# A change to a kernel

A Trainium2 kernel in raw Bass. Each change is traced through the code before it is run; then its result is given, and at the end why.

## The inputs

From the reference program:

~~~python
kernel_name = 'mk_flamingo_gated_d1_seqx_r4_81cfc3'
~~~

The reference program's inputs, by name, type and shape:

~~~text
x: float32 [16, 256, 512]
ctx_2048: float32 [16, 256, 512]
g_xattn: float32 [1]
g_ffn: float32 [1]
L0_xattn_Wi: float32 [1536, 16]
L0_xattn_bi: float32 [16]
L0_xattn_Wf: float32 [1536, 16]
L0_xattn_bf: float32 [16]
L0_xattn_ln_scale: float32 [512]
L0_ffn_input_ids: int32 [4, 256]
L0_ffn_gate_w: float32 [16, 512]
L0_ffn_gate_b: float32 [16]
L0_ffn_W1: float32 [16, 352, 512]
L0_ffn_W3: float32 [16, 352, 512]
L0_ffn_W2: float32 [16, 512, 352]
L0_ffn_Ws1: float32 [352, 512]
L0_ffn_Ws3: float32 [352, 512]
L0_ffn_Ws2: float32 [512, 352]
~~~

## The kernel

This version passes the check below. Parts that the changes do not touch are left out, as marked.

~~~python
from collections import namedtuple
from contextlib import ExitStack
import numpy as np
import concourse.bass as bass
from concourse import mybir
F32 = mybir.dt.float32
F32R = mybir.dt.float32r
BF16 = mybir.dt.bfloat16
U32 = mybir.dt.uint32
ACT = mybir.ActivationFunctionType
ALU = mybir.AluOpType
AX = mybir.AxisListType
P = 128
B, S, D = 16, 256, 512
NH, DH = 16, 32
NT = B * S // P
DC = D // P
E, FI, CAP = 16, 352, 256
# ... lines 19 to 22 left out
ROW = D + E
# ... lines 24 to 28 left out
class Chain:
    def __init__(self, eng, sem):
        self.eng, self.sem, self.n, self.base = eng, sem, 0, 0
    def link(self, ins):
        self.n += 1
        ins.then_inc(self.sem, 1)
        self.eng.wait_ge(self.sem, self.base + self.n)
# ... lines 36 to 41 left out
class Pools:
    def __init__(self, nc, ctx):
        self.nc, self.ctx = nc, ctx
    def sb(self, name, shape, dt=F32):
        return self.ctx.enter_context(self.nc.sbuf_tensor(name, shape, dt))
    def ps(self, name, shape, dt=F32):
        return self.ctx.enter_context(self.nc.psum_tensor(name, shape, dt))
    def sem(self, name):
        return self.ctx.enter_context(self.nc.semaphore(name))
def load_rows(eng, g, d, p, s):
    eng.dma_start(g.xres[:, bass.ds(4 * p, 4), :],
                  d.x[bass.ds(2 * p, 2)].rearrange("b (t p) d -> p (b t) d", p=P)).then_inc(g.x_in[s], 16)
def setup_stage(nc, g, d):
    with ExitStack() as ctx:
        a = Pools(nc, ctx)
        wkv = a.sb("wkv", [P, 2, DC, 2 * NH])
        loaded, const, ch = map(a.sem, ("s0_loaded", "s0_const", "s0_chain"))
# ... lines 59 to 101 left out
def norm_project_stage(nc, g, d):
    tag = "g"
    PAIRS = B // 2
    with ExitStack() as ctx:
# ... lines 106 to 109 left out
        xn = a.sb(tag + "xn", [P, 2, 4, D])
        part = [a.sb(f"{tag}part{k}", [P, S]) for k in range(2)]
        xT = [a.sb(f"{tag}xT{k}", [P, DC, S]) for k in range(2)]
        psT = [a.ps(f"{tag}psT{k}", [P, DC, S]) for k in range(2)]
        psG = [a.ps(f"{tag}psG{k}", [P, 512]) for k in range(2)]
        psF = [a.ps(f"{tag}psF{k}", [P, 512]) for k in range(2)]
        chain, var_ready, rs_ready, xn_ready, turned, xt_ready, projected, part_ready, folded, kept = map(
            a.sem, [f"{tag}_{n}" for n in ("chain", "var_ready", "rs_ready", "xn_ready", "turned", "xt_ready",
# ... lines 118 to 121 left out
        c_in = [a.sem(f"{tag}_c_in{k}") for k in range(2)]
        stored = [a.sem(f"{tag}_stored{k}") for k in range(2)]
        emptied = a.sem("g_emptied")
        later_in = a.sem("g_later_in")
# ... lines 126 to 140 left out
        def _(sp):
            def load_x(p, s):
                load_rows(sp, g, d, p, s)
            def store(p):
                for k in range(2):
                    sp.wait_ge(kept, 2 * p + k + 1)
                    for w in range(2):
                        sp.dma_start(d.gt[w, bass.ds(2 * p + k, 1)].rearrange("b h t -> (b h) t"),
                                     gst[k][w * NH:(w + 1) * NH, :]).then_inc(stored[k], 16)
# ... lines 150 to 152 left out
            later = [
                (g.wr[:, :, 0:E], d.gate_wT.rearrange("(c p) n -> p c n", p=P)),
                (g.coef[:, :], d.ln_scale.to_broadcast([P, D])),
                (g.gate_b[:, :], d.gate_b.to_broadcast([P, E])),
# ... lines 157 to 163 left out
            with sp.Fori(0, (PAIRS - 4) // 2) as i:
                for q in range(2):
                    refill(2 * i + q + 2, q)
                    store(2 * i + q)
            for p in range(PAIRS - 4, PAIRS):
                store(p)
# ... lines 170 to 173 left out
        def _(dve):
# ... lines 175 to 187 left out
            def norm(i, r):
                p, s, t0 = 2 * i + r, r % 2, 4 * (2 * i + r)
                dve.wait_ge(rs_ready, p + 1)
                if r >= 2:
                    dve.wait_ge(turned, 2 * p - 2)
                for k in range(4):
                    last = nc.vector.tensor_scalar(xn[:, s, k, :], g.xres[:, bass.ds(t0 + k, 1), :].rearrange("p a d -> p (a d)"),
                                                   mv[:, s, k, 0:1], g.rs_stage[:, s, k:k + 1],
                                                   ALU.subtract, ALU.mult)
                last.then_inc(xn_ready, 1)
# ... lines 198 to 204 left out
        def _(pool):
            def step(i, r, is_last):
                p, s = 2 * i + r, r % 2
                pool.wait_ge(var_ready, p + 1)
                if r >= 2:
                    pool.wait_ge(xn_ready, p - 1)
# ... lines 211 to 213 left out
        def _(pe):
            def turn(i, r):
                p, s = 2 * i + r, r % 2
                pe.wait_ge(xn_ready, p + 1)
                for k in range(2):
                    if r >= 1:
                        pe.wait_ge(emptied, 2 * p + k - 1)
                    for c in range(DC):
                        for j in range(2):
                            last = nc.tensor.transpose(psT[k][:, c, j * P:(j + 1) * P],
                                                       xn[:, s, 2 * k + j, c * P:(c + 1) * P], g.ident[:, :])
                    last.then_inc(turned, 1)
            def project(i, r):
                p, s = 2 * i + r, r % 2
                for k in range(2):
                    n = 2 * p + k
                    pe.wait_ge(xt_ready, n + 1)
# ... lines 231 to 234 left out
                    for c in range(DC):
                        last = nc.tensor.matmul(psG[k][32 * c:32 * c + 32, 0:S], g.wg[:, c, :],
                                                xT[k][:, c, :], start=True, stop=False)
                    for c in range(DC):
                        last = nc.tensor.matmul(psG[k][32 * c:32 * c + 32, 0:S], g.wc[:, c, :], cT[s][:, k, c, :],
                                                start=False, stop=True)
                    last.then_inc(projected, 1)
# ... lines 242 to 250 left out
            def step(i, r, is_last):
                turn(i, r)
# ... lines 253 to 257 left out
        def _(act):
# ... lines 259 to 261 left out
            def copy(i, r):
                p = 2 * i + r
                for k in range(2):
                    n = 2 * p + k
                    act.wait_ge(turned, n + 1)
                    if r >= 1:
                        act.wait_ge(projected, n - 1)
                    nc.scalar.activation(xT[k][:, :, :], psT[k][:, :, :], ACT.Copy).then_inc(xt_ready, 1)
                    nc.scalar.activation(g.qT_all[:, bass.ds(n * DC, DC), :], psT[k][:, :, :],
                                         ACT.Copy).then_inc(emptied, 1)
            def sums(i, r):
                p = 2 * i + r
                for k in range(2):
                    n = 2 * p + k
                    act.wait_ge(projected, n + 1)
                    if r >= 1:
                        act.wait_ge(folded, n - 1)
                    nc.scalar.activation(part[k][:, :], psG[k][:, 0:S], ACT.Copy).then_inc(part_ready, 1)
            def keep(i, r):
                p = 2 * i + r
                for k in range(2):
# ... lines 283 to 286 left out
                    nc.scalar.activation(gst[k][:, :], psF[k][0:2 * NH, 0:S], ACT.Copy).then_inc(kept, 1)
# ... lines 288 to 304 left out
def gate_stage(nc, g, d):
    with ExitStack() as ctx:
# ... lines 307 to 311 left out
        am = a.sb("gam", [P, 2, 2, S])
# ... lines 313 to 318 left out
        chain, abs_ready, e_ready, exps_go, exps, ex_turned, saved = map(
            a.sem, ["gt_" + n for n in ("chain", "abs", "e", "exps_go", "exps", "ex_turned", "saved")])
        parts_ready, tanh_ready, part_made, rest_ready = map(a.sem, ("gt_parts", "gt_tanh", "gt_part_made", "gt_rest"))
        head_in = [a.sem(f"gt_head_in{k}") for k in range(2)]
        block = ctx.enter_context(nc.Block())
        @block.vector
        def _(dve):
# ... lines 326 to 339 left out
            for k in range(2):
                c.link(nc.vector.tensor_tensor_scan(F[:, k, :], ones[:, :], f[:, k, :], 0.0, ALU.mult, ALU.add))
                c.link(nc.vector.scalar_tensor_tensor(out=am[:, k, 0, :], in0=head[:, k, 0, :], scalar=g.bias[:, 0:1],
                                                      in1=F[:, k, :], op0=ALU.add, op1=ALU.subtract))
                c.link(nc.vector.tensor_tensor_scan(M[:, k, :], am[:, k, 0, :], am[:, k, 0, :], -3.0e38, ALU.max, ALU.max))
                nc.vector.tensor_scalar(am[:, k, 1, :], M[:, k, :], -1.0, None, ALU.mult)
                c.link(nc.vector.tensor_tensor(m[:, k, :], F[:, k, :], M[:, k, :], ALU.add))
                nc.vector.sem_inc(exps_go, 1)
                for q in range(3 if k == 1 else 0):
                    src = (am if q == 0 else rest)[:, k, :, :]
# ... lines 350 to 357 left out
        def _(act):
# ... lines 359 to 363 left out
            for k in range(2):
                act.wait_ge(exps_go, k + 1)
                nc.scalar.activation(ex[:, k, 0, :], am[:, k, 0, 0:P], ACT.Exp, bias=am[:, k, 1, P - 1:P])
                nc.scalar.activation(ex[:, k, 1, :], am[:, k, 1, P:S], ACT.Exp, bias=M[:, k, P - 1:P])
                nc.scalar.activation(ex[:, k, 2:4, :].rearrange("p a t -> p (a t)"), m[:, k, :], ACT.Exp,
                                     scale=-1.0).then_inc(exps, 1)
                for q in range(3 if k == 0 else 0):
                    if q > 0:
                        act.wait_ge(rest_ready, q)
                    nc.scalar.activation(parts[:, 0, :, q, :], (am if q == 0 else rest)[:, 0, :, :],
                                         ACT.Copy).then_inc(part_made, 1)
        @block.tensor
        def _(pe):
            for k in range(2):
                pe.wait_ge(exps, k + 1)
                for n, q in enumerate((0, 2, 3)):
                    last = nc.tensor.transpose(psE[k][:, n, :], ex[:, k, q, :], g.ident[:, :])
                last.then_inc(ex_turned, 1)
        @block.gpsimd
        def _(pool):
            nc.gpsimd.memset(g.aml[:, :, :], 1.0)
            nc.gpsimd.memset(g.amr[:, :, :], 1.0)
            for q in range(2):
                pool.wait_ge(part_made, q + 1)
                nc.gpsimd.tensor_tensor(rest[:, 0, :, :], (am if q == 0 else rest)[:, 0, :, :], parts[:, 0, :, q, :],
                                        ALU.subtract).then_inc(rest_ready, 1)
        @block.sync
        def _(sp):
            for k in range(2):
                sp.dma_start(head[:, k, :, :], d.gt.rearrange("w b h t -> (b h) w t")[k * P:(k + 1) * P]).then_inc(head_in[k], 16)
            for k in range(2):
                sp.wait_ge(exps, k + 1)
                sp.dma_start(d.em.rearrange("b h t -> (b h) t")[k * P:(k + 1) * P], ex[:, k, 1, :]).then_inc(saved, 16)
# ... lines 397 to 400 left out
                for w in range(2):
                    sp.dma_start(d.am[w].rearrange("q b h t -> (b h) q t")[k * P:(k + 1) * P], parts[:, k, w, :, :]).then_inc(saved, 16)
            sp.wait_ge(saved, 96)
def attention_stage(nc, g, d):
    with ExitStack() as ctx:
# ... lines 406 to 408 left out
        ctxs = [a.sb(f"ctxs{u}", [P, 2, D]) for u in range(2)]
# ... lines 410 to 425 left out
        (filled, emptied, v_ready, qk_done, c_done, inter_done, back_done, sq_ready, o_taken, red_done, ve_ready,
         x_done, t_ready, kk_ready, qsc_ready, state_zero, weights_set, y_ready, chain, pch, ach) = map(
            a.sem, ["at_" + n for n in (
# ... lines 429 to 431 left out
        ctx_in = [a.sem(f"at_ctx_in{u}") for u in range(2)]
        em_in = a.sem("at_em_in")
        kT_in = [a.sem(f"at_kT_in{u}") for u in range(2)]
        q_in = [a.sem(f"at_q_in{u}") for u in range(2)]
        am_in = [a.sem(f"at_am_in{c}") for c in range(2)]
        block = ctx.enter_context(nc.Block())
        R0, RPL, LOOPS = 3, 4, 7
        assert R0 + RPL * LOOPS + 1 == NT
# ... lines 440 to 463 left out
        def _(sp):
# ... lines 465 to 469 left out
            def load_em(b):
                for k in range(4):
                    src = d.em[bass.ds(b, 1)].rearrange("b (g k) t -> k b g t", k=4)[k]
                    sp.dma_start(emb[32 * k:32 * k + 32, :, :], src.broadcast_to([32, DC, P])).then_inc(em_in, 16)
            def load_decay(b, c):
                lo = 32 * c
                sp.dma_start(aml[lo + 3:lo + 6, :, :], d.am[0][:, bass.ds(b, 1), :, c * P:(c + 1) * P].rearrange(
                    "q b h t -> q (b h) t")).then_inc(am_in[c], 16)
                sp.dma_start(amr[lo:lo + 3, :, :], d.am[1][:, bass.ds(b, 1), :, c * P:(c + 1) * P].rearrange(
# ... lines 479 to 488 left out
            for b in range(1, B):
# ... lines 490 to 497 left out
                if b + 1 < B:
# ... lines 499 to 504 left out
        def _(pe):
# ... lines 506 to 584 left out
            def drain(i, r):
                pe.wait_ge(c_done, 4 * NT)
# ... lines 587 to 594 left out
        def _(act):
# ... lines 596 to 600 left out
            def keep_output(use, src):
                act.wait_ge(filled, use + 1)
                nc.scalar.activation(outT[:, :, :].rearrange("p c t -> p (c t)"), src[:, :], ACT.Copy).then_inc(emptied, 1)
            def keep_state(use, src):
                act.wait_ge(filled, use + 1)
                for k in range(4):
                    last = nc.scalar.activation(state[32 * k:32 * k + 32, :, k, :],
                                                src[32 * k:32 * k + 32, 0:DC * DH].rearrange("p (g e) -> p g e", e=DH),
                                                ACT.Copy, scale=SCALE)
# ... lines 610 to 651 left out
        def _(dve):
            c_ = Chain(dve, chain)
            def tm(kind, i, r):
                return g.tmE[:, kind, bass.ds(batch(i, r) * NH, NH)].rearrange("p (a h) -> p a h", a=2)
# ... lines 656 to 703 left out
        def _(pool):
# ... lines 705 to 762 left out
            def step(i, r, is_last):
# ... lines 764 to 766 left out
                elif not is_last:
# ... lines 768 to 782 left out
class Side:
    def __init__(self, pieces):
        self.pieces, self.ahead, self.over = pieces, -SLOTS, False
    def issue(self, slot, count):
        for _ in range(count):
            if self.over or slot < self.ahead:
                return
            try:
                self.ahead = next(self.pieces) or self.ahead
            except StopIteration:
                self.over = True
    def finish(self):
        while not self.over:
            self.issue(SLOTS * B, 1)
Unit = namedtuple("Unit", "q p wset slot shared rows out")
def mixture_stage(nc, g, d):
    with ExitStack() as ctx:
        a = Pools(nc, ctx)
        raw13 = a.sb("raw13", [P, DC, 2 * FI])
        raw2 = a.sb("raw2", [P, FC, D])
# ... lines 803 to 805 left out
        w2 = [[a.sb(f"w2{p}{k}", [P, FC, D], F32R) for p in "hl"] for k in range(2)]
        xrows = [a.sb(f"xrows{k}", [P, 2, ROW]) for k in range(2)]
        xs = [[a.sb(f"x{p}{k}", [P, DC, S], F32R) for p in "hl"] for k in range(2)]
        hs = [[a.sb(f"h{p}{k}", [P, FC, S], F32R) for p in "hl"] for k in range(2)]
        sg = a.sb("sg", [P, FC, S])
        ystage = a.sb("ystage", [P, 2, D])
        xn = a.sb("xnorm", [P, 4, D])
        eidx, sidx = a.sb("eidx", [P, 2 * E], U32), a.sb("sidx", [P, 2 * E], U32)
# ... lines 814 to 817 left out
        idx, gk, pk = [a.sb("rt_" + n, [P, 2, NT]) for n in ("idx", "gk", "pk")]
        chi, clo = [a.sb("rt_" + n, [P, 2 * NT]) for n in ("chi", "clo")]
        den = a.sb("rt_den", [P, NT])
        idh, idf, none = [a.sb("rt_" + n, [P, 2 * E]) for n in ("idh", "idf", "none")]
        width13, width2 = DC * 2 * FI, FC * D
        over13 = [nc.alloc_sbuf_tensor_at(f"over13{p}", [P, width13], F32, offset=at13 + 4 * width13 * (2 + n))
                  for n, p in enumerate("hl")]
        over2 = [nc.alloc_sbuf_tensor_at(f"over2{p}", [P, width2], F32, offset=at2 + 4 * width2 * (2 + n))
# ... lines 826 to 832 stand in the diff
        oh = f2h[:, 0:2 * D].rearrange("p (k t e) -> p k t e", k=2, e=E)
        pos = tile(f2h, 2 * D)
        tot, keep, upto = [f2l[:, k * D:(k + 1) * D].rearrange("p (e t) -> p e t", t=NT) for k in range(3)]
        topi = f2l[:, 0:8 * NT].bitcast(U32).rearrange("p (t e) -> p t e", e=8)
        picked = f13l[:, 0:2 * D].rearrange("p (k t e) -> p k t e", k=2, e=E)
        tmp = ab
        chosen = f13h[:, 4 * D:4 * D + D // 2].bitcast(BF16).rearrange("p (t e) -> p t e", e=E)
        over = f2l[:, 0:64 * 9].rearrange("p (n x) -> p n x", x=9)
        oh_lo = f2l[:, D:D + 64 * 16].bitcast(BF16).rearrange("p (n x) -> p n x", x=32)
        oh_hi = f2h[:, 2 * D:2 * D + 64 * 8].rearrange("p (n x) -> p n x", x=8)
        line = lambda t: t.rearrange("p k n -> p (k n)")
        left = [f.bitcast(BF16).rearrange("p (n v e j) -> p n v e j", v=4, e=E, j=2)
                for f in (line(xn[:, :, :]), f13h[:, 0:4 * D])]
        right = [f.bitcast(BF16).rearrange("p (n f x) -> p n f x", f=2, x=32)
                 for f in (line(ystage[:, :, :]), f13l[:, 2 * D:4 * D])]
        dense = tile(f13l, 2 * D)
        share = tile(f13l, 3 * D)
        psT = a.ps("psT", [P, DC, P])
        psH = [a.ps(f"psH{m}", [P, 2, S]) for m in range(FC)]
        psY = [a.ps(f"psY{j}", [P, D]) for j in range(2)]
        psR = a.ps("psR", [P, DC, P])
        psG = a.ps("psG", [P, 512])
        (turned, xh_ready, xl_ready, h_done, sg_ready, hh_done, hh_high, hl_ready, y_done, y_taken, wh13, wl13, wh2,
         wl2) = map(a.sem, ("turned", "xh_ready", "xl_ready", "h_done", "sg_ready", "hh_done", "hh_high", "hl_ready",
                            "y_done", "y_taken", "wh13", "wl13", "wh2", "wl2"))
        (var_ready, rs_ready, xn_ready, r_turned, xt_ready, projected, chain) = map(
            a.sem, ("var_ready", "rs_ready", "xn_ready", "r_turned", "xt_ready", "projected", "r_chain"))
        (abs_ready, e_ready, sp_ready, score_ready, chosen_ready, counted, gk_ready, lo_ready, right_ready, left_ready,
         inv_done, idf_ready, idx_turned, eidx_ready, dense_ready, routed, w_taken, pool_chain, hold) = map(
            a.sem, ("rt_abs", "rt_e", "rt_sp", "rt_score", "rt_chosen", "rt_counted", "rt_gk", "rt_lo", "rt_right",
                    "rt_left", "rt_inv", "rt_idf", "rt_idx_turned", "rt_eidx", "rt_dense", "routed", "w_taken", "rt_pool", "hold"))
        w_in = [a.sem(f"w_in{k}") for k in range(DC + 2)]
        rows_in = [a.sem(f"rows_in{k}") for k in range(2)]
# ... lines 866 to 871 stand in the diff
        rows_of = [P] * (FC - 1) + [FLAST]
        def early(q):
            return Unit(q, q % 2, 0, 0, True, 16 * (q // 2), 0)
        def expert(i, r):
            return Unit(B + 2 * i + r, r % 2, 2 * i + r + 1, (r + 1) % 2, False, 32 * i + 32 * (r // 2 + 1),
                        32 * i + 16 * r)
# ... lines 878 to 885 stand in the diff
                for s, _ in enumerate(gen):
                    side.issue(SLOTS * q + s, pieces(SLOTS * q + s))
            side.finish()
            for r in range(R0):
                list(step(expert(0, r - 1) if r > 0 else early(B - 1), expert(0, r), expert(0, r + 1)))
# ... lines 891 to 895 left out
        def _(sync):
# ... lines 897 to 909 left out
                sync.dma_start(raw2[:, 0:FC - 1, :], src[0:full, :].rearrange("(k p) n -> p k n", p=P)).then_inc(w_in[DC], 16)
                sync.dma_start(raw2[0:FLAST, FC - 1, :], src[full:FI, :]).then_inc(w_in[DC + 1], 16)
            def keep_rows(b):
# ... lines 913 to 935 stand in the diff
                load_rows(q)
                store(q - 5)
                if q == B - 2:
                    sync.wait_ge(dense_ready, 1)
                    sync.dma_start(d.xn[:, D:ROW].rearrange("(t p) e -> p t e", p=P), dense).then_inc(dense_out, 16)
            for b in range(B - 5, B - 2):
                store(b)
            load13(2)
            store(B - 2)
            for k in range(2, E + 1):
                if k < E:
                    load13(k + 1)
                load2(k)
                if k == 2:
                    store(B - 1)
            sync.wait_ge(out_done, 16 * B)
            for k in range(2):
                sync.wait_ge(y_out[k], 16 * E)
# ... lines 954 to 969 stand in the diff
                if m == 0 and v == 0:
                    pe.wait_ge(xl_ready, 2 * u.q + 2)
                    pe.wait_ge(wh13, DC * u.wset + DC)
                    pe.wait_ge(wl13, DC * u.wset + DC)
                if v == 0 and not (isinstance(u.q, int) and u.q == 0):
# ... lines 975 to 982 left out
            def back(u, j):
# ... lines 984 to 988 left out
                if not (isinstance(u.q, int) and u.q == 0):
# ... lines 990 to 995 left out
                last.then_inc(y_done, 1)
            def step(before, u, after):
                for m in range(FC):
# ... lines 999 to 1005 stand in the diff
                    if before:
                        back(before, j)
                    yield
            def router():
                for t in range(NT + 1):
                    if t < NT:
                        pe.wait_ge(xn_ready, t + 1)
                        if t >= 1:
                            pe.wait_ge(xt_ready, t)
                        for c in range(DC):
                            last = nc.tensor.transpose(psR[:, c, :], xn[:, t % 4, c * P:(c + 1) * P], g.ident[:, :])
                        last.then_inc(r_turned, 1)
                    if t >= 1:
                        n = t - 1
# ... lines 1020 to 1026 stand in the diff
                yield AT_COUNT
                pe.wait_ge(chosen_ready, 1)
                ch = chosen.rearrange("p t e -> p (t e)")
                nc.tensor.matmul(psR[:, :, :].rearrange("p c t -> p (c t)"), g.before[:, :], ch, start=True, stop=True)
                nc.tensor.matmul(psG[:, :], g.onesb[:, :], ch, start=True, stop=True).then_inc(counted, 1)
                yield AT_INVERT
                pe.wait_ge(left_ready, 1)
                pe.wait_ge(right_ready, 2)
                for n in range(2 * NT):
                    k, t = n // NT, n % NT
                    last = nc.tensor.matmul(psR[:, 0, 0:64], left[k][:, t, :, :, :].rearrange("p v e j -> p (v e j)"),
                                            right[k][:, t, :, :].rearrange("p f x -> p (f x)"), start=(n == 0), stop=(n == 2 * NT - 1))
                    if n % 16 == 15 and n + 1 < 2 * NT:
                        yield
                last.then_inc(inv_done, 1)
                yield AT_TURN
                pe.wait_ge(idf_ready, 1)
                for v in range(4):
                    at = slice(32 * v, 32 * v + 32)
# ... lines 1046 to 1054 stand in the diff
        @block.scalar
# ... lines 1056 to 1063 stand in the diff
                if not (isinstance(u.q, int) and u.q == 0):
                    act.wait_ge(hl_ready, 3 * u.q - 2 + m)
                nc.scalar.activation(sg[0:n, m, :], psH[m][0:n, 0, :], ACT.Silu).then_inc(sg_ready, 1)
            def high(u, m):
                n = rows_of[m]
                act.wait_ge(hh_done, 3 * u.q + m + 1)
                nc.scalar.activation(hs[u.p][0][0:n, m, :], sg[0:n, m, :], ACT.Copy).then_inc(hh_high, 1)
            def split13(u):
                for c in range(DC):
                    act.wait_ge(w_in[c], 16 * u.wset + 16)
                    if c == 0 and isinstance(u.wset, int) and u.wset == 1:
                        act.wait_ge(routed, 1)
                        act.wait_ge(dense_out, 16)
                    nc.scalar.activation(w13[u.slot][0][:, c, :], raw13[:, c, :], ACT.Copy).then_inc(wh13, 1)
            def split2(u):
                act.wait_ge(w_in[DC], 16 * u.wset + 16)
                nc.scalar.activation(w2[u.slot][0][:, 0:FC - 1, :], raw2[:, 0:FC - 1, :], ACT.Copy).then_inc(wh2, 1)
                act.wait_ge(w_in[DC + 1], 16 * u.wset + 16)
                nc.scalar.activation(w2[u.slot][0][0:FLAST, FC - 1, :], raw2[0:FLAST, FC - 1, :], ACT.Copy).then_inc(wh2, 1)
            def stage(u, j):
                if not (isinstance(u.q, int) and u.q < B + 1):
                    act.wait_ge(y_out[j], u.out)
                act.wait_ge(y_done, 2 * u.q + j + 1)
                if j == 0:
                    act.wait_ge(w_taken, u.q - B + 1)
                nc.scalar.activation(ystage[:, j, :], psY[j][:, :], ACT.Copy, scale=wsel[:, u.p, j:j + 1]).then_inc(y_taken, 1)
            def step(before, u, after):
                yield
                silu(u, 0)
                if after:
                    split_x(after, 0)
# ... lines 1095 to 1098 left out
                if after:
                    split_x(after, 1)
                yield
                high(u, 1)
                if after and new_set(u, after):
                    split13(after)
# ... lines 1105 to 1111 left out
                if before and not before.shared:
                    for j in range(2):
                        stage(before, j)
                yield
# ... lines 1116 to 1129 stand in the diff
                nc.scalar.activation(score, sp, ACT.Sqrt).then_inc(score_ready, 1)
                yield AT_RIGHT
                act.wait_ge(lo_ready, 1)
                for k in range(2):
                    last = nc.scalar.activation(right[k][:, :, 1, :], oh_lo[:, NT * k:NT * (k + 1), :], ACT.Copy, scale=g.lane[:, 0:1])
                last.then_inc(right_ready, 1)
            def split0(n):
                act.wait_ge(w_in[n], 16)
                nc.scalar.activation(pieces0[n][1], pieces0[n][0], ACT.Copy).then_inc(wh13 if n < DC else wh2, 1)
# ... lines 1139 to 1146 stand in the diff
            for j in range(2):
                stage(expert(LOOPS, R0), j)
        @block.vector
        def _(dve):
            c = Chain(dve, chain)
# ... lines 1152 to 1158 stand in the diff
                dve.wait_ge(sg_ready, 3 * u.q + m + 1)
                nc.vector.tensor_tensor(sg[0:n, m, :], sg[0:n, m, :], psH[m][0:n, 1, :], ALU.mult).then_inc(hh_done, 1)
            def split13(u):
# ... lines 1162 to 1174 left out
            def add(u):
                b = u.q
                for j in range(2):
                    dve.wait_ge(y_done, 2 * u.q + j + 1)
                    nc.vector.scalar_tensor_tensor(out=row(2 * b + j), in0=psY[j][:, :], scalar=g.tanh[:, 1:2], in1=row(2 * b + j),
                                                   op0=ALU.mult, op1=ALU.add).then_inc(y_taken, 1)
            def take_weights(u, before):
                if not before.shared:
                    dve.wait_ge(y_taken, 2 * before.q + 2)
                e = u.q - B
                nc.vector.tensor_copy(wsel[:, u.p, :], xrows[u.p][:, :, bass.ds(D + e, 1)].rearrange("p j o -> p (j o)")).then_inc(w_taken, 1)
            def step(before, u, after):
                yield
                gated(u, 0)
                if after:
                    split_x(after, 0)
# ... lines 1191 to 1193 left out
                if after:
                    split_x(after, 1)
                yield
                if after and new_set(u, after):
                    split13(after)
# ... lines 1199 to 1204 left out
                if before and before.shared:
                    add(before)
                if after and not after.shared:
                    take_weights(after, before)
                yield
            def router():
                def measure(p):
                    s = p % 2
                    for k in range(4):
                        last = nc.vector.bn_stats(stats[:, s, k, :], row(4 * p + k))
# ... lines 1215 to 1222 left out
                def norm(p):
                    s = p % 2
                    dve.wait_ge(rs_ready, p + 1)
                    for k in range(4):
# ... lines 1227 to 1234 stand in the diff
                yield from measure(0)
                for p in range(B // 2):
                    if p + 1 < B // 2:
                        yield from measure(p + 1)
                    yield from norm(p)
                yield AT_LOGITS
                dve.wait_ge(projected, NT)
                c.link(nc.vector.tensor_copy(logits, psG[:, :].rearrange("p (t e) -> p t e", e=E)))
                nc.vector.scalar_tensor_tensor(out=ab, in0=logits, scalar=-1.0, in1=logits, op0=ALU.mult,
                                               op1=ALU.max).then_inc(abs_ready, 1)
                yield AT_POLY
# ... lines 1246 to 1257 left out
                yield AT_SELECT
                dve.wait_ge(score_ready, 1)
                bias = g.gate_b[:, :].rearrange("p (o e) -> p o e", o=1).broadcast_to([P, NT, E])
                c.link(nc.vector.tensor_tensor(sel, score, bias, ALU.add))
# ... lines 1262 to 1273 stand in the diff
                for k in range(2):
                    c.link(nc.vector.tensor_copy(idx[:, k, :], topi[:, :, k]))
                    mine = idx[:, k, :].rearrange("p (t o) -> p t o", o=1).broadcast_to([P, NT, E])
                    c.link(nc.vector.tensor_tensor(oh[:, k, :, :], ids, mine, ALU.is_equal))
                    yield
                nc.vector.tensor_tensor(chosen, oh[:, 0, :, :], oh[:, 1, :, :], ALU.add).then_inc(chosen_ready, 1)
                c.link(nc.vector.memset(keep, 1.0))
                c.link(nc.vector.memset(keep[:, :, 0:1], 0.0))
# ... lines 1282 to 1304 stand in the diff
                nc.vector.tensor_tensor(oh_lo, spread(clo[:, :], 32), across(g.iota[:, 0:32], 32), ALU.is_equal).then_inc(lo_ready, 1)
                yield
                for k in range(2):
                    dve.wait_ge(xn_out[k], 8 * B)
                for k in range(2):
                    each = oh[:, k, :, :].rearrange("p n (e o) -> p n e o", o=1).broadcast_to([P, NT, E, 2])
                    for v in range(4):
# ... lines 1312 to 1318 stand in the diff
                dve.wait_ge(inv_done, 1)
                c.link(nc.vector.tensor_scalar(idh[:, :], psR[:, 0, 0:32], float(P), None, ALU.mult))
                nc.vector.tensor_tensor(idf[:, :], idh[:, :], psR[:, 0, 32:64], ALU.add).then_inc(idf_ready, 1)
                yield AT_INDEX
                dve.wait_ge(idx_turned, 1)
                numbers = psG[:, 0:2 * E]
# ... lines 1325 to 1333 left out
                c.link(nc.vector.tensor_tensor(gk[:, :, :], gk[:, :, :],
                                               den[:, :].rearrange("p (o t) -> p o t", o=1).broadcast_to([P, 2, NT]), ALU.mult))
                yield
                for k, to in enumerate((dense, share)):
                    mine = gk[:, k, :].rearrange("p (t o) -> p t o", o=1).broadcast_to([P, NT, E])
# ... lines 1339 to 1344 left out
            side = Side(router())
            side.issue(-1, 12)
            for j in range(2):
                split_x(early(0), j)
            split13(early(0))
            walk(dve, step, side, lambda slot: 2 if slot < AT_LOGITS else 1)
        @block.gpsimd
        def _(pool):
            pieces0 = shared_pieces(raw13, raw2, w13[0], w2[0])
            last_row = pool.to_reg(NT * P - 1)
# ... lines 1355 to 1366 left out
                                        ALU.subtract).then_inc(hl_ready, 1)
            def fetch(k):
                q = B + k
# ... lines 1370 to 1378 stand in the diff
                        out=xrows[q % 2][:, j, :], out_offset=None, in_=d.xn[:, :],
                        in_offset=bass.IndirectOffsetOnAxis(ap=eidx[:, 2 * k + j:2 * k + j + 1], axis=0),
                        bounds_check=last_row, oob_is_err=False).then_inc(fetched[q % 2], 16)
            def give(k):
                q = B + k
                if k == 0:
                    pool.wait_ge(out_done, 16 * B)
# ... lines 1386 to 1395 left out
            def step(u):
                for s in range(SLOTS):
                    if s in (2, 4, 6):
                        rest(u, s // 2 - 1)
                    if s == 0 and u.q - 2 >= B:
                        give(u.q - 2 - B)
                    if s == 1 and 0 <= u.q + 2 - B < E:
                        fetch(u.q + 2 - B)
                    yield
            def router():
                def power(p):
                    s = p % 2
                    pool.wait_ge(var_ready, p + 1)
                    if p >= 2:
                        pool.wait_ge(xn_ready, 4 * p - 4)
                    nc.gpsimd.tensor_tensor(g.rs_stage[:, s, :], var[:, s, :], g.neghalf[:, 0:4], ALU.pow).then_inc(rs_ready, 1)
                for p in range(B // 2):
                    power(p)
                    yield 4 * p - 1
                yield AT_COUNT
                pool.wait_ge(chosen_ready, 1)
                every = score.rearrange("p (o t) e -> p o t e", o=1).broadcast_to([P, 2, NT, E])
                c.link(nc.gpsimd.tensor_tensor(picked, every, oh, ALU.mult))
                yield
                n = E // 2
# ... lines 1421 to 1425 left out
                yield AT_RIGHT
                pool.wait_ge(lo_ready, 1)
                for k in range(2):
                    at = slice(NT * k, NT * (k + 1))
                    tiles = g.iota[:, 0:NT].rearrange("p (t o) -> p t o", o=1).broadcast_to([P, NT, 32])
# ... lines 1431 to 1434 left out
            side = Side(router())
            side.issue(-1, 2)
            for n, (whole, upper, lower) in enumerate(pieces0[DC:]):
                pool.wait_ge(wh2, n + 1)
                nc.gpsimd.tensor_tensor(lower, whole, upper.bitcast(F32), ALU.subtract).then_inc(wl2, 1)
            for q in range(B):
                for s, _ in enumerate(step(early(q))):
                    side.issue(SLOTS * q + s, 1)
            side.finish()
            for k in range(E):
                list(step(expert(0, k)))
            for k in range(E - 2, E):
                give(k)
def build(nc, d):
    with ExitStack() as ctx:
        a = Pools(nc, ctx)
        class g:
            xres = a.sb("xres", [P, NT, D])
            ident = a.sb("ident", [P, P])
            before = a.sb("before", [P, P], BF16)
            onesb = a.sb("onesb", [P, P], BF16)
            neghalf = a.sb("neghalf", [P, NH])
            iota = a.sb("iota", [P, 32])
            lane = a.sb("lane", [P, 1])
            wr = a.sb("wr", [P, DC, 32])
            fold = a.sb("fold", [P, 32])
            bias = a.sb("bias", [P, 2])
            gate_b = a.sb("gate_b_rows", [P, E])
            branch = a.sb("branch", [P, 2])
            tanh = a.sb("tanh", [P, 2])
            idle = a.sb("idle", [P, 2])
            rs_stage = a.sb("rs_stage", [P, 2, 4])
            x_in = [a.sem(f"x_in{k}") for k in range(2)]
        with ExitStack() as cell:
            c = Pools(nc, cell)
            g.identb = c.sb("identb", [P, P], BF16)
            g.causal = c.sb("causal", [P, 4, P], BF16)
            g.coef = c.sb("coef", [P, D])
            g.qT_all = c.sb("qT_all", [P, B * DC, S])
            g.tmE = c.sb("tmE", [P, 3, B * NH])
            g.aml = c.sb("aml", [38, NH, P], BF16)
            g.amr = c.sb("amr", [38, NH, P], BF16)
            with ExitStack() as gates:
                t = Pools(nc, gates)
                g.wg = t.sb("wg", [P, DC, 2 * NH])
                g.wc = t.sb("wc", [P, DC, 2 * NH])
                setup_stage(nc, g, d)
                norm_project_stage(nc, g, d)
                gate_stage(nc, g, d)
            attention_stage(nc, g, d)
        mixture_stage(nc, g, d)
def kernel(**inputs):
# ... lines 1487 to 1492 left out
    cat = lambda *xs: _np.concatenate(xs, axis=-1)
    w1, w3, w2 = v["L0_ffn_W1"], v["L0_ffn_W3"], v["L0_ffn_W2"]
    arrays = {
        "x": v["x"], "ctx": v["ctx_2048"], "ctxT": v["ctx_2048"].transpose(0, 2, 1),
        "g_xattn": v["g_xattn"].reshape(1, 1), "g_ffn": v["g_ffn"].reshape(1, 1),
        "wgate": cat(v["L0_xattn_Wi"], v["L0_xattn_Wf"]).reshape(3, D, 2 * NH),
        "gbias": cat(v["L0_xattn_bi"][:, None], v["L0_xattn_bf"][:, None]),
        "ln_scale": v["L0_xattn_ln_scale"].reshape(1, D),
        "gate_wT": v["L0_ffn_gate_w"].T, "gate_b": v["L0_ffn_gate_b"].reshape(1, E),
# ... lines 1502 to 1505 left out
    ins = {name: nc.dram_tensor(name, a.shape, _mybir.dt.from_np(a.dtype), kind="ExternalInput").ap()
           for name, a in arrays.items()}
    program(nc, ins)
# ... lines 1509 to 1524 stand in the diff
~~~

## The check

Each version is built for the chip and then run in the instruction-level simulator with its race detector on. The run must end, and the outputs must be finite and agree with the reference within bounds. A version can fail by a data race, a semaphore race, a deadlock, NaN or inf, wrong values, a read of memory that it has not written, or a refusal by the build. The simulator fills memory that was never written with NaN and refuses most reads of bytes that still belong to an earlier tile.

## Change 1, to the kernel above

~~~diff
--- before.py
+++ after.py
@@ -826,7 +826,7 @@
                  for n, p in enumerate("hl")]
         f13h, f13l, f2h, f2l = [t[:, :] for t in (*over13, *over2)]
         tile = lambda f, lo: f[:, lo:lo + NT * E].rearrange("p (t e) -> p t e", e=E)
-        xT = [f13h[:, k * D:(k + 1) * D].rearrange("p (c t) -> p c t", t=P) for k in range(2)]
+        xT = [f13l[:, k * D:(k + 1) * D].rearrange("p (c t) -> p c t", t=P) for k in range(4)]
         logits, ab, e = [tile(f13h, k * D) for k in (2, 3, 4)]
         lu, mask, sp, score, sel = [tile(f13l, k * D) for k in range(5)]
         top = f13l[:, 5 * D:5 * D + 8 * NT].rearrange("p (t e) -> p t e", e=8)
@@ -866,6 +866,7 @@
         fetched = [a.sem(f"fetched{k}") for k in range(2)]
         y_out = [a.sem(f"y_out{k}") for k in range(2)]
         xn_out = [a.sem(f"xn_out{k}") for k in range(2)]
+        xT_out = [a.sem(f"xT_out{k}") for k in range(4)]
         out_done, dense_out = a.sem("out_done"), a.sem("dense_out")
         block = ctx.enter_context(nc.Block())
         R0, LOOPS = 3, (E - 4) // 2
@@ -878,8 +879,8 @@
         assert B % 2 == 0 and E % 2 == 0
         def new_set(u, v):
             return not (u.shared and v.shared)
-        AT_LOGITS, AT_EXP, AT_POLY, AT_SQRT, AT_SELECT = 36, 38, 40, 45, 47
-        AT_COUNT, AT_PLACE, AT_RIGHT, AT_INVERT, AT_IDS, AT_TURN, AT_INDEX = 59, 61, 70, 76, 81, 83, 85
+        AT_LOGITS, AT_EXP, AT_POLY, AT_SQRT, AT_SELECT = 34, 35, 36, 40, 41
+        AT_COUNT, AT_PLACE, AT_RIGHT, AT_INVERT, AT_IDS, AT_TURN, AT_INDEX = 59, 60, 73, 84, 89, 91, 93
         def walk(eng, step, side, pieces):
             for q in range(B):
                 gen = step(early(q - 1) if q > 0 else None, early(q), early(q + 1) if q + 1 < B else expert(0, 0))
@@ -913,23 +914,30 @@
                 sync.wait_ge(xn_ready, 2 * b + 2)
                 sync.dma_start(d.xn[2 * b * P:2 * (b + 1) * P, 0:D].rearrange("(k p) n -> p k n", p=P),
                                xn[:, 2 * (b % 2):2 * (b % 2) + 2, :]).then_inc(xn_out[b % 2], 16)
+            def keep_turned(t):
+                sync.wait_ge(xt_ready, t + 1)
+                sync.dma_start(d.xT[t], xT[t % 4].rearrange("p c t -> p (c t)")).then_inc(xT_out[t % 4], 16)
             def load_rows(q):
-                sync.wait_ge(xn_out[q % 2], 16 * (q // 2 + 1))
+                for j in range(2):
+                    sync.wait_ge(xT_out[(2 * q + j) % 4], 16 * ((2 * q + j) // 4))
                 if q >= 4:
-                    sync.wait_ge(turned, 2 * q - 2)
-                sync.dma_start(xrows[q % 2][:, :, 0:D], d.xn[2 * q * P:2 * (q + 1) * P, 0:D].rearrange(
-                    "(j p) n -> p j n", p=P)).then_inc(rows_in[q % 2], 16)
+                    sync.wait_ge(xl_ready, 2 * q - 2)
+                sync.dma_start(xrows[q % 2][:, :, 0:D], d.xT[2 * q:2 * q + 2].rearrange("j p n -> p j n")).then_inc(rows_in[q % 2], 16)
             def store(b):
                 sync.wait_ge(y_taken, 2 * b + 2)
                 sync.dma_start(d.out[b].rearrange("(j p) n -> p j n", p=P), g.xres[:, 2 * b:2 * b + 2, :]).then_inc(out_done, 16)
             load13(0)
             load2(0)
-            for b in range(B):
-                keep_rows(b)
-                if b in (2, 3, 7, 11, 15):
-                    load_rows((2, 3, 4, 5, 6)[(2, 3, 7, 11, 15).index(b)])
-                elif b in (9, 13):
-                    store((b - 9) // 4)
+            for b in range(B + 1):
+                if b < B:
+                    keep_rows(b)
+                for t in (2 * b - 2, 2 * b - 1):
+                    if t >= 4:
+                        keep_turned(t)
+                if b in (3, 4, 8, 12, 16):
+                    load_rows((2, 3, 4, 5, 6)[(3, 4, 8, 12, 16).index(b)])
+                elif b in (10, 14):
+                    store((b - 10) // 4)
             load13(1)
             load2(1)
             for q in range(7, B):
@@ -954,16 +962,11 @@
         @block.tensor
         def _(pe):
             def turn(u, j):
-                own = isinstance(u.q, int) and u.q < 2
-                if own:
-                    pe.wait_ge(xn_ready, 2 * u.q + j + 1)
-                elif j == 0:
-                    pe.wait_ge(rows_in[u.p] if u.shared else fetched[u.p], u.rows)
-                if not (isinstance(u.q, int) and 2 * u.q + j == 0):
-                    pe.wait_ge(xl_ready, 2 * u.q + j)
+                if j == 0:
+                    pe.wait_ge(fetched[u.p], u.rows)
+                pe.wait_ge(xl_ready, 2 * u.q + j)
                 for c in range(DC):
-                    row = xn[:, 2 * u.q + j, c * P:(c + 1) * P] if own else xrows[u.p][:, j, c * P:(c + 1) * P]
-                    last = nc.tensor.transpose(psT[:, c, :], row, g.ident[:, :])
+                    last = nc.tensor.transpose(psT[:, c, :], xrows[u.p][:, j, c * P:(c + 1) * P], g.ident[:, :])
                 last.then_inc(turned, 1)
             def hidden(u, m, v):
                 n, x, w = rows_of[m], xs[u.p], w13[u.slot]
@@ -999,7 +1002,7 @@
                     hidden(u, m, 0)
                     yield
                     hidden(u, m, 1)
-                    if m < 2 and after:
+                    if m < 2 and after and not after.shared:
                         turn(after, m)
                     yield
                 for j in range(2):
@@ -1020,7 +1023,7 @@
                         if t == NT:
                             pe.wait_ge(xt_ready, NT)
                         for c in range(DC):
-                            last = nc.tensor.matmul(psG[:, n * E:(n + 1) * E], xT[n % 2][:, c, :], g.wr[:, c, 0:E],
+                            last = nc.tensor.matmul(psG[:, n * E:(n + 1) * E], xT[n % 4][:, c, :], g.wr[:, c, 0:E],
                                                     start=(c == 0), stop=(c == DC - 1))
                         last.then_inc(projected, 1)
                     yield
@@ -1046,9 +1049,7 @@
                     last = nc.tensor.matmul(psG[at, 0:32], idf[at, :], g.ident[at, at], start=True, stop=True)
                 last.then_inc(idx_turned, 1)
             side = Side(router())
-            turn(early(0), 0)
-            turn(early(0), 1)
-            side.issue(-1, 1)
+            side.issue(-1, 2)
             walk(pe, step, side, lambda slot: 1)
             for j in range(2):
                 back(expert(LOOPS, R0), j)
@@ -1056,8 +1057,16 @@
         def _(act):
             pieces0 = shared_pieces(raw13, raw2, w13[0], w2[0])
             def split_x(u, j):
-                act.wait_ge(turned, 2 * u.q + j + 1)
-                nc.scalar.activation(xs[u.p][0][:, :, j * P:(j + 1) * P], psT[:, :, :], ACT.Copy).then_inc(xh_ready, 1)
+                if not u.shared:
+                    act.wait_ge(turned, 2 * (u.q - B) + j + 1)
+                    whole = psT[:, :, :]
+                elif u.q < 2:
+                    act.wait_ge(xt_ready, 2 * u.q + j + 1)
+                    whole = xT[2 * u.q + j]
+                else:
+                    act.wait_ge(rows_in[u.p], u.rows)
+                    whole = xrows[u.p][:, j, 0:D].rearrange("p (c t) -> p c t", t=P)
+                nc.scalar.activation(xs[u.p][0][:, :, j * P:(j + 1) * P], whole, ACT.Copy).then_inc(xh_ready, 1)
             def silu(u, m):
                 n = rows_of[m]
                 act.wait_ge(h_done, 3 * u.q + m + 1)
@@ -1116,14 +1125,20 @@
             def router():
                 for t in range(NT):
                     act.wait_ge(r_turned, t + 1)
-                    if t >= 2:
-                        act.wait_ge(projected, t - 1)
-                    nc.scalar.activation(xT[t % 2], psR[:, :, :], ACT.Copy).then_inc(xt_ready, 1)
+                    if t >= 4:
+                        act.wait_ge(projected, t - 3)
+                        if t < 8:
+                            act.wait_ge(xl_ready, t - 3)
+                        else:
+                            act.wait_ge(xT_out[t % 4], 16 * (t // 4 - 1))
+                    nc.scalar.activation(xT[t % 4], psR[:, :, :], ACT.Copy).then_inc(xt_ready, 1)
                     yield
                 yield AT_EXP
                 act.wait_ge(abs_ready, 1)
                 nc.scalar.activation(e, ab, ACT.Exp, scale=-1.0).then_inc(e_ready, 1)
                 act.wait_ge(e_ready, 1)
+                for k in range(4):
+                    act.wait_ge(xT_out[k], 16 * (NT // 4 - 1))
                 nc.scalar.activation(lu, e, ACT.Ln, bias=1.0).then_inc(e_ready, 1)
                 yield AT_SQRT
                 act.wait_ge(sp_ready, 1)
@@ -1139,8 +1154,8 @@
             side = Side(router())
             nc.scalar.preload_act_table_set("silu_and_others")
             for j in range(2):
+                side.issue(-1, 1)
                 split_x(early(0), j)
-            side.issue(-1, 1)
             for n in range(DC + 2):
                 split0(n)
             walk(act, step, side, lambda slot: 1)
@@ -1152,7 +1167,13 @@
             row = lambda t: g.xres[:, t, :]
             def split_x(u, j):
                 dve.wait_ge(xh_ready, 2 * u.q + j + 1)
-                nc.vector.tensor_tensor(xs[u.p][1][:, :, j * P:(j + 1) * P], psT[:, :, :],
+                if not u.shared:
+                    whole = psT[:, :, :]
+                elif u.q < 2:
+                    whole = xT[2 * u.q + j]
+                else:
+                    whole = xrows[u.p][:, j, 0:D].rearrange("p (c t) -> p c t", t=P)
+                nc.vector.tensor_tensor(xs[u.p][1][:, :, j * P:(j + 1) * P], whole,
                                         xs[u.p][0][:, :, j * P:(j + 1) * P].bitcast(F32), ALU.subtract).then_inc(xl_ready, 1)
             def gated(u, m):
                 n = rows_of[m]
@@ -1227,8 +1248,6 @@
                         if p >= 1:
                             dve.wait_ge(r_turned, 4 * p - 3 + k)
                             dve.wait_ge(xn_out[k // 2], 16 * p)
-                        if p == 1:
-                            dve.wait_ge(turned, k + 1)
                         nc.vector.tensor_scalar(xn[:, k, :], row(4 * p + k), mv[:, s, k, 0:1], g.rs_stage[:, s, k:k + 1],
                                                 ALU.subtract, ALU.mult).then_inc(xn_ready, 1)
                         yield
@@ -1262,12 +1281,12 @@
                 yield
                 for t in range(NT):
                     last = nc.vector.max(top[:, t, :], sel[:, t, :])
-                    if t % 16 == 15:
+                    if t % 8 == 7 and t < NT - 1:
                         yield
                 c.link(last)
                 for t in range(NT):
                     last = nc.vector.max_index(topi[:, t, :], top[:, t, :], sel[:, t, :])
-                    if t % 8 == 7:
+                    if t % 4 == 3 and t < NT - 1:
                         yield
                 c.link(last)
                 ids = g.iota[:, 0:E].rearrange("p (o e) -> p o e", o=1).broadcast_to([P, NT, E])
@@ -1282,23 +1301,28 @@
                 yield AT_PLACE
                 dve.wait_ge(counted, 1)
                 c.link(nc.vector.tensor_copy(tot, psG[:, :].rearrange("p (t e) -> p e t", e=E)))
+                yield
                 c.link(nc.vector.tensor_tensor_scan(line(upto), line(keep), line(tot), 0.0, ALU.mult, ALU.add))
                 yield
                 c.link(nc.vector.tensor_tensor(upto, upto, tot, ALU.subtract))
+                yield
                 c.link(nc.vector.tensor_tensor(pos, upto.rearrange("p e t -> p t e"),
                                                psR[:, :, :].rearrange("p c t -> p (c t)").rearrange("p (t e) -> p t e", e=E), ALU.add))
                 yield
                 for k in range(2):
                     c.link(nc.vector.tensor_tensor(tmp, pos, oh[:, k, :, :], ALU.mult))
+                    yield
                     c.link(nc.vector.tensor_reduce(pk[:, k, :], tmp, AX.X, ALU.add))
                     yield
                 places = pk[:, :, :].rearrange("p k t -> p (k t)")
                 spread = lambda x, n: x.rearrange("p (n o) -> p n o", o=1).broadcast_to([P, 2 * NT, n])
                 across = lambda x, n: x.rearrange("p (o n) -> p o n", o=1).broadcast_to([P, 2 * NT, n])
                 c.link(nc.vector.tensor_scalar(clo[:, :], places, 1.0 / 32, None, ALU.mult))
+                yield
                 c.link(nc.vector.tensor_tensor(over, spread(clo[:, :], 9), across(g.iota[:, 0:9], 9), ALU.is_ge))
                 yield
                 nc.vector.tensor_tensor(oh_hi, over[:, :, 0:8], over[:, :, 1:9], ALU.subtract)
+                yield
                 c.link(nc.vector.tensor_reduce(chi[:, :], over[:, :, 1:9], AX.X, ALU.add))
                 c.link(nc.vector.scalar_tensor_tensor(out=clo[:, :], in0=chi[:, :], scalar=-32.0, in1=places, op0=ALU.mult, op1=ALU.add))
                 yield
@@ -1312,7 +1336,7 @@
                         half = oh_hi[:, NT * k:NT * (k + 1), :].rearrange("p n (j v) -> p n v j", v=4)[:, :, v, :].rearrange(
                             "p n (o j) -> p n o j", o=1).broadcast_to([P, NT, E, 2])
                         last = nc.vector.tensor_tensor(left[k][:, :, v, :, :], each, half, ALU.mult)
-                        if v % 2 == 1 and (k, v) != (1, 3):
+                        if (k, v) != (1, 3):
                             yield
                 last.then_inc(left_ready, 1)
                 yield AT_IDS
@@ -1370,9 +1394,11 @@
                 if k == 0:
                     pool.wait_ge(eidx_ready, 1)
                     pool.wait_ge(dense_out, 16)
-                pool.wait_ge(turned, 2 * q - 2)
                 if k >= 2:
+                    pool.wait_ge(turned, 2 * k - 2)
                     pool.wait_ge(w_taken, k - 1)
+                else:
+                    pool.wait_ge(xl_ready, 2 * q - 2)
                 held()
                 for j in range(2):
                     nc.gpsimd.indirect_dma_start(
@@ -1509,16 +1535,17 @@
     r = _run(nc, [arrays], core_ids=[0])
     return r.results[0]["out"]
 class Dram:
-    def __init__(self, ins, out, gt, am, em, xn):
+    def __init__(self, ins, out, gt, am, em, xn, xT):
         self.x, self.ctx, self.ctxT = ins["x"], ins["ctx"], ins["ctxT"]
         self.g_xattn, self.g_ffn, self.wgate, self.gbias = ins["g_xattn"], ins["g_ffn"], ins["wgate"], ins["gbias"]
         self.ln_scale, self.gate_wT, self.gate_b = ins["ln_scale"], ins["gate_wT"], ins["gate_b"]
         self.w13T, self.w2T, self.ws13T, self.ws2T = ins["w13T"], ins["w2T"], ins["ws13T"], ins["ws2T"]
-        self.out, self.gt, self.am, self.em, self.xn = out, gt, am, em, xn
+        self.out, self.gt, self.am, self.em, self.xn, self.xT = out, gt, am, em, xn, xT
 def program(nc, ins):
     out = nc.dram_tensor("out", (B, S, D), F32, kind="ExternalOutput").ap()
     gt = nc.dram_tensor("gates", (2, B, NH, S), F32, kind="Internal").ap()
     am = nc.dram_tensor("am", (2, 3, B, NH, S), BF16, kind="Internal").ap()
     em = nc.dram_tensor("em", (B, NH, P), F32, kind="Internal").ap()
     xn = nc.dram_tensor("xn", (NT * P, ROW), F32, kind="Internal").ap()
-    build(nc, Dram(ins, out, gt, am, em, xn))
+    xT = nc.dram_tensor("xT", (NT, P, D), F32, kind="Internal").ap()
+    build(nc, Dram(ins, out, gt, am, em, xn, xT))
~~~

### Trace

1. Hunks in order.
 - `xT` moves from two slots in `f13h` to four in `f13l` (columns 0 to 4*512).
 - Four semaphores `xT_out` are added.
 - The slot constants `AT_*` are retimed.
 - Sync gains `keep_turned(t)`, a new `load_rows` and a shifted `b` loop to 16.
 - PE `turn` serves only experts, and its `own` branch goes. `if m < 2 and after and not after.shared` is new, and the prologue becomes `side.issue(-1, 2)`.
 - ACT and DVE `split_x` read `xT` or `xrows` for shared units.
 - ACT's router gets slot waits and a wait before `Ln`, and its prologue interleaves.
 - DVE loses `wait_ge(turned, k + 1)` and gets more yields.
 - Pool `fetch` waits `xl_ready` or `turned`.
 - DRAM `xT` of (32, 128, 512) is added.

2. Space and aliases. `f13l` is 4*704 = 2816 columns. `xT` takes 0 to 2048. `lu, mask, sp, score` take the same four blocks; `sel` at 2048 and `top` at 2560 lie outside. `logits` at `f13h` 1024 is unaffected. No allocated SBUF grows. Both halves of `f13h`/`f13l` are the second weight slot, whose split waits `routed` and `dense_out`.

3. Rewrites of an `xT` slot by ACT. For t=4: `projected` 1 (PE read tile 0) and `xl_ready` 1 (DVE read tile 0 for unit 0, after ACT's own copy). For t=7: `projected` 4, `xl_ready` 4, which is unit 1, j=1. For t=8: `xT_out[0]` at 16*(2-1)=16, the store of tile 4. For t=31: `xT_out[3]` at 96, six stores (7,11,...,27). Every reader of the old tile is covered.

4. Does `lu` overwrite a tile still being stored? Tiles 4 to 31 give seven stores per slot, 112. ACT waits 16*(32//4-1)=112 on all four before `Ln`. PE's reads end before `projected` 32, which DVE awaits before `abs_ready`. `lu` is safe. `mask` and `sp` are written in lines left out; if DVE waits the second `e_ready` before them, they are covered too. Those lines are not shown, so nothing is charged to them.

5. `load_rows`. q=2 waits `xT_out[0]` and `[1]` at 16, tiles 4 and 5. q=15 waits `[2]` and `[3]` at 112, tiles 30 and 31. Tiles 0 to 3 are never stored, and no load reads them, because units 0 and 1 read `xT` directly. Reuse of `xrows`: q=4 waits `xl_ready` 6, exactly unit 2, j=1. `rows` for q=2 is 16, for q=15 it is 112; seven loads per parity agree. Stores that share an `xT_out` semaphore are not in flight together, since tile t+4 cannot be written until tile t's store is counted. That respects the Trainium skill's DMA page on one semaphore with two DMAs.

6. Is DVE ordered behind the row load? It waits `xh_ready`, which ACT increments after waiting `rows_in` and reading. In direct reads, ACT waits `xt_ready` for its own write. Shapes: `xT[...]` is [128,4,128], the slice of `xrows` rearranges to the same, and DRAM [2,128,512] maps to [128,2,512]. Both inputs of the DVE subtraction start at partition 0, so the quadrant rule is kept.

7. Count of `turned`. The first increment now belongs to expert 0. ACT waits 2*(16-16)+0+1=1, then 2. PE waits `xl_ready` 32 first. `fetch(0)` waits `xl_ready` 30 (unit 14), `fetch(1)` waits 32 (unit 15), `fetch(2)` waits `turned` 2 (expert 0). The last, `fetch(15)`, waits 28, expert 13. All match the previous user of `xrows`. The removed DVE wait protected reads of `xn` by the old `turn`; that read is gone, and `r_turned` and `xn_out` still cover PE and DMA.

8. The gather reads `d.xn`, while `load_rows` no longer waits `xn_out`. DVE waits both `xn_out` at 128 before `left`, and `left_ready`, `inv_done`, `idf_ready`, `idx_turned`, `eidx_ready` lead to Pool. The order stands.

9. Prologue. PE turns tile 0, then tile 1 after `xt_ready` 1. ACT copies tile 0, splits j=0, copies tile 1, splits j=1. PE's first `hidden` needs `xl_ready` 2, all available. In step 0 ACT issues tile 2 before `split_x(early(1), 0)`; tile 3 needs one yield in lines 1095 to 1098 (left out) before the j=1 split. Eight slots per step and the PE layout point to two yields there.

10. Can PE's earlier tiles starve? PE now issues tile t at slot t-2, one sooner. Tile 4 needs `xn_ready` 5 before DVE's slot-3 work, by which DVE has issued 12+6=18 pieces. If `measure` yields M times, that tile is piece 3M+5: 17 for M=4, and 20 for M=5, which would stall. M lies in left-out lines. Four makes the prologue's 12 exactly two measures plus one norm, and 2 pieces per slot exactly one tile per slot. For M=4, before the last pair tile 4p+k is piece 8p+9+k against 8p+2k+10 issued, and the last pair, with no `measure` ahead of it, comes earlier: enough throughout.

11. Sync's chain. At b, `keep_rows(b)` needs tile 2b+1, hence a turn of tile 2b-3 and an ACT copy of 2b-4, hence at most the store of 2b-8, done at b-3. No loop. At b=8 `load_rows(4)` waits `xl_ready` 6, met around slot 11; the next store needed is tile 16 for ACT's tile 20 at slot 18. At b=10 `store(0)` waits `y_taken` 2 near slot 15, while ACT tile 24 is slot 22. At b=14 `store(1)` ends near slot 23; tiles 28 to 31 then need only be stored before ACT's slot 35. `load_rows(5)` and `(6)` precede slots 33 and 41.

12. Later phases. Select from 41: `sel`, four maxima pieces, index pieces to about 52, `chosen` about 54, before 59. Place from 60: tot, scan, sub, pos 63, four pieces to 67, clo 68, over 69, oh_hi 70, chi 71, `lo_ready` about 72; right at 73. Eight `left` pieces end about 80, before 84. PE's four inversion pieces end at 87, ids 89, turn 91, index 93; Pool's first fetch is slot 113. Expected order holds.

13. Weighing. Slot reuse, counters, shapes and the DRAM round trip all close. The open points are the unseen first write of `mask` and the yields of `measure`. The riskiest new access is ACT overwriting an `xT` slot under a running store, closed by `act.wait_ge(xT_out[t % 4], 16 * (t // 4 - 1))`. The forecast is a pass, with a race or a stall as the remaining danger.

Verdict before the run: it passes the check (chance of passing: 77 in 100).

### Result

The version passed the check. It also gave the right result on a Trainium2 chip.

## Why change 1 passed

A near version deadlocked:

~~~text
DeadlockException: Deadlock detected!
simulate(): machine quiescent with 51 timeline(s) still parked — deadlock:
  core 0 I-3095: parked on SemWait { wait: SyncWait { sync_type: semaphore, id: 218, ant_name: Some("xT_out0"), wait_mode: sem_ge_imm, wait_value: Some(32), wait_reg: None }, receive_overhead_ns: 0 }
  core 0 I-3729: parked on SemWait { wait: SyncWait { sync_type: semaphore, id: 182, ant_name: Some("xt_ready"), wait_mode: sem_ge_imm, wait_value: Some(11), wait_reg: None }, receive_overhead_ns: 29 }
  core 0 I-6347: parked on SemWait { wait: SyncWait { sync_type: semaphore, id: 220, ant_name: Some("xT_out2"), wait_mode: sem_ge_imm, wait_valu
~~~

From that version to this one:

~~~diff
--- before.py
+++ after.py
@@ -920,5 +920,5 @@
             def load_rows(q):
                 for j in range(2):
-                    sync.wait_ge(xT_out[(2 * q + j) % 4], 16 * ((2 * q + j) // 4 + 1))
+                    sync.wait_ge(xT_out[(2 * q + j) % 4], 16 * ((2 * q + j) // 4))
                 if q >= 4:
                     sync.wait_ge(xl_ready, 2 * q - 2)
~~~

The easiest place to break is `load_rows`, because `xT_out` does not count from tile 0. The printed loop stores only `if t >= 4`, so the first increment of `xT_out[0]` belongs to tile 4. For q=2 the code asks for `16 * ((2 * q + j) // 4)` = 16 on slots 0 and 1, which `keep_turned(4)` and `keep_turned(5)` supply at b=3, just before the load. For q=15, tiles 30 and 31 need 112, and each slot gets exactly seven stores.

The near version adds one round: q=2 asks for 32. That count needs tile 8's store, which the same sync stream issues only at b=5, behind the wait. The message's `xT_out0` wait of 32 fits this. Tile 6 is then never stored, so ACT's copy of tile 10 cannot pass `xT_out[2]` at 16, which likely is the cut-off `xT_out2` entry. ACT stops at ten copies, and likely PE is the engine parked on `xt_ready` 11.

The offset rule comes from the code. The Trainium skill's DMA page adds that only the full 16 of a DMA means its data landed. ACT's wait before it overwrites a slot keeps two stores of one slot from being in flight together.

The trace in hindsight. The forecast was right. Steps 4 and 5 decided it, with wait 16 at q=2, 112 at q=15 and seven stores per slot; step 11 adds the issue order. Step 4 left the first write of `mask` and `sp` open, step 9 inferred two yields in left-out lines, and step 10 guessed that `measure` yields four times; the slot estimates of steps 11 and 12 also take eight slots per step. The clean run shows no stall or race from these, but does not show the yield counts themselves. The chip run agreed with the reference.

To carry over. When a ring's first tiles skip the store that increments its semaphores, count the waits from the first stored tile. Check also that the waiting queue has already issued every store which that count needs.
